# A change to a kernel

A Trainium2 kernel in raw Bass. Each change is traced through the code before it is run; then its result is given, and at the end why.

## The inputs

The reference program's inputs, by name, type and shape:

~~~text
x: float32 [2, 256, 256]
ctx_1024: float32 [2, 4096, 256]
mask_1x1xSxS2_bk1: bool [1, 1, 256, 4096]
L0_xattn_w_q: float32 [256, 256]
L0_xattn_b_q: float32 [256]
L0_xattn_w_k: float32 [256, 256]
L0_xattn_b_k: float32 [256]
L0_xattn_w_v: float32 [256, 256]
L0_xattn_b_v: float32 [256]
L0_xattn_w_o: float32 [256, 256]
L0_xattn_b_o: float32 [256]
L0_attn_Wq: float32 [256, 256]
L0_attn_Wk: float32 [256, 256]
L0_attn_Wv: float32 [512, 256]
L0_attn_Wg: float32 [512, 256]
L0_attn_Wo: float32 [256, 512]
L0_attn_gnorm_w: float32 [128]
L0_ffn_gate_w: float32 [256, 8]
L0_ffn_gate_b: float32 [8]
L0_ffn_expert_w: float32 [8, 256, 256]
L0_ffn_expert_b: float32 [8, 256]
~~~

## The kernel

This version passes the check below. Parts that the changes do not touch are left out, as marked.

~~~python
from contextlib import ExitStack, contextmanager
import numpy as np
import concourse.bass as bass
from concourse import mybir
F32 = mybir.dt.float32
BF16 = mybir.dt.bfloat16
I32 = mybir.dt.int32
U8 = mybir.dt.uint8
U16 = mybir.dt.uint16
ALU = mybir.AluOpType
ACT = mybir.ActivationFunctionType
AXX = mybir.AxisListType.X
AXXY = mybir.AxisListType.XY
P = 128
NB = 2
NQ = 256
D = 256
NKEY = 4096
NBLK = NKEY // P
NH, DK = 16, 16
QT = NQ // P
TT = NB * QT
KIN = D // P
KB = 7
CH = KB * P
HC = CH // 2
G = 4
NG = NH // G
STAGES = NB * NG
E1 = DK + 1
PADV = 32
# ... lines 32 to 38 left out
NPROD = len(K_PART)
MROW = NPROD * DK
COLS = 32
KROWS = MROW + 4
HF = P // DK
HIDDEN = -1e30
FLOOR_NEG = 1e20
ALL_HIDDEN = QT * (P // 2) * 257
RH, RDK, RDV = 4, 64, 128
NV = RH * RDV
NE = 8
# ... lines 50 to 53 left out
TILES = QT * G
NT = STAGES * TILES
NU = STAGES * KB
NVP = 4
PROBS = 6
# ... lines 59 to 62 left out
FIRST_TILES = 10
def tile_steps():
    out = []
    for m in range(NT):
        st, i = divmod(m, TILES)
# ... lines 68 to 71 left out
        else:
            out.append(KB * (st - 1) - 4 + KB * i // TILES)
    return out
# ... lines 75 to 85 stand in the diff
A0, QB, S0, OB, XB = 0, 2, 4, 6, 7
XB_USES = [("rows", 0)]
for n_ in range(NU):
    XB_USES += [("out", OUT_AT[n_])] if n_ in OUT_AT else []
# ... lines 90 to 98 stand in the diff
       "combined": STAGES, "hide_ready": 1, "pad_taken": 1, "masks_loaded": 32, "ctx_loaded0": 16, "ctx_loaded1": 16,
       "mrows_loaded0": 8 * STAGES, "mrows_loaded1": 8 * STAGES,
       "k_stacked0": 96, "k_stacked1": 96, "k_stacked2": 96, "k_stacked3": 96,
       "dve_chain": DVE_CHAIN}
# ... lines 103 to 109 stand in the diff
SIDE_AT = {what: n for n, what in enumerate(SIDES)}
TB, SIDE = 0, 2
AT_BANKS = (0, 1, 5, 6)
TWO_BANKS = 6
# ... lines 114 to 119 stand in the diff
    def __init__(self, sems, it, loop):
        self.sems, self.it, self.loop = sems, it, loop
        self.ring = GENERAL_RING if loop else RING
# ... lines 123 to 125 left out
    def at(self, name, n):
        return self.sems[name], (self.it * PER[name] + n if self.loop else n)
    def key(self, name, n):
        if self.loop:
            return self.at(name, n + 1)
# ... lines 131 to 145 stand in the diff
    with ExitStack() as ctx:
# ... lines 147 to 151 left out
        identb = sb("identb", [P, P], BF16)
# ... lines 153 to 156 left out
        xnT = sb("xnT", [P, KIN, TT * P])
        wq = sb("wq", [P, KIN, D])
        wk = sb("wk", [P, KIN, D])
# ... lines 160 to 163 left out
        bk = sb("bk", [P, KIN])
# ... lines 165 to 175 left out
        blocks = sb("blocks", [P, NBLK])
# ... lines 177 to 193 left out
        x1 = mask_room[:, 0:TT * D].rearrange("p (t c) -> p t c", t=TT)
        x2 = mask_room[:, TT * D:2 * TT * D].rearrange("p (t c) -> p t c", t=TT)
        ctxT = sb("ctxT", [P, NB, KIN, CH])
# ... lines 197 to 201 left out
        k_full = sb("k_full", [P, 2, CH])
        kpart = sb("kpart", [P, KIN, 3, CH], BF16)
        kstack = sb("kstack", [P, NB, NH, CH], BF16)
        qstack = sb("qstack", [P, NH, NB, NQ], BF16)
        vals = sb("vals", [P, NB, KB, VROW])
        prob = sb("prob", [P, PROBS, 2 * NQ])
# ... lines 208 to 214 left out
        mpart = sb("mpart", [P, 2, QT, 4, G], BF16)
# ... lines 216 to 222 left out
        nwts = sb("nwts", [P, TT, NE])
# ... lines 224 to 226 left out
        wT = sb("wT", [NE, TT, P])
# ... lines 228 to 248 left out
        w_exp = [ctx_room[:, 0:NE * D].rearrange("p (e n) -> p e n", e=NE),
                 kpart_room[:, 0:2 * NE * D].bitcast(F32).rearrange("p (e n) -> p e n", e=NE)]
# ... lines 251 to 264 left out
        bank = ctx.enter_context(nc.psum_tensor("bank", [P, 8, 512], F32))
        xbank_b = bank[:, XB, :].bitcast(BF16)
# ... lines 267 to 276 left out
        only = Chunk({n: sem(n) for n in [*(n for n in PER if n not in LOOP_ONLY), *("first_k_" + n for n in ("hi", "taken", "mid", "cut"))]}, 0, False)
# ... lines 278 to 292 left out
        def _(sp):
# ... lines 294 to 326 left out
            def load_rows(c, st):
                b, g = divmod(st, NG)
                sp.wait_ge(*c.at("mrows_ready", st + 1))
                sp.dma_start(qstack[MROW:KROWS, G * g:G * g + G, b, :], mrows[:, st % 2, :]).then_inc(c[f"mrows_loaded{st % 2}"], 16)
            def late_weights():
                sp.dma_start(w_ret[:, :, :], a["w_ret"].rearrange("(c p) n -> p c n", p=P)).then_inc(s["late_loaded"], 16)
                sp.dma_start(w_reto[:, :, :], a["w_reto"].rearrange("(c p) n -> p c n", p=P)).then_inc(s["late_loaded"], 16)
# ... lines 334 to 363 left out
            with sp.If(fast > 0):
# ... lines 365 to 383 stand in the diff
                stack_second_batch()
# ... lines 385 to 455 left out
                pool.tensor_copy(kpart[:, f, 0, :], full).then_inc(c["k_hi"], 1)
# ... lines 457 to 459 left out
                pool.tensor_tensor(full, full, kpart[:, f, 0, :], ALU.subtract).then_inc(c["k_rest"], 1)
# ... lines 461 to 463 left out
                pool.tensor_copy(kpart[:, f, 1, :], full).then_inc(c["k_mid"], 1)
# ... lines 465 to 467 left out
                pool.tensor_tensor(kpart[:, f, 2, :], full, kpart[:, f, 1, :], ALU.subtract).then_inc(c["k_cut"], 1)
# ... lines 469 to 542 left out
        def _(pe):
# ... lines 544 to 558 left out
            def queries(n):
# ... lines 560 to 563 left out
                out = bank[:, S0 + 1, f * NQ:(f + 1) * NQ] if b else bank[:, QB + f, 0:NQ]
                for i in range(KIN):
                    mm = pe.matmul(out, wq[:, i, f * P:(f + 1) * P], xnT[:, i, b * NQ:(b + 1) * NQ], start=(i == 0), stop=(i == KIN - 1),
# ... lines 567 to 575 stand in the diff
                return c.at("max_read", n + 1)
            def take_pair(c, kind, n):
                at = c.ring_at[kind, n]
                if at >= 2:
                    if c.loop:
                        settle(pe)
                    pe.wait_ge(*release(c, *c.ring[at - 2]))
                return c.pair(kind, n)
            def keys_half(c, n, h):
                b, f = divmod(n, KIN)
                if c.loop:
                    settle(pe)
                if n == 0 and h == 0 and not c.loop:
                    pe.wait_ge(s["ctx_half"], 16)
# ... lines 590 to 606 stand in the diff
                        mm = pe.matmul(out[:, (k - blocks[0]) * D:(k - blocks[0] + 1) * D], ctxT[:, b, i, k * P:(k + 1) * P], wv[:, i, :],
                                       start=(i == 0), stop=(i == KIN - 1))
                mm.then_inc(c["v_ready"], 1)
            def values(c, n):
                if n == 0:
                    pe.wait_ge(s["wv_loaded"], 16)
                if n >= 2:
                    pe.wait_ge(*c.at("v_evac", n - 1))
# ... lines 615 to 621 stand in the diff
                qt, j = divmod(i, G)
# ... lines 623 to 651 left out
            def take_last_bank(c, kind, st):
                n = XB_AT[kind, st]
                if n:
                    if c.loop:
                        settle(pe)
                    kind, st = XB_USES[n - 1]
                    pe.wait_ge(*c.at("mrows_ready" if kind == "rows" else "combined", st + 1))
# ... lines 659 to 665 left out
            def first_rows():
                pe.wait_ge(*only.at("max_cut", 1))
                pe.wait_ge(*only.at("v_evac", NVP))
                pe.wait_ge(s["odd_counted"], 1)
                pe.wait_ge(s["ident_ready"], 16 + 1)
                for half_, where in enumerate((XB, OB)):
                    for hh in range(2):
                        for qt in range(QT):
                            mm = pe.matmul(bank[MROW:KROWS, where, hh * NQ + qt * P:hh * NQ + (qt + 1) * P],
# ... lines 675 to 686 stand in the diff
                pe.wait_ge(*c.at("outT_ready", st + 1))
                take_last_bank(c, "out", st)
                for qt in range(QT):
                    mm = pe.transpose(bank[:, XB, qt * P:(qt + 1) * P], outT[:, st % 2, qt * P:(qt + 1) * P], ident[:, :])
                mm.then_inc(c["out_turned"], 1)
            def scores(c, u, jj):
# ... lines 693 to 707 stand in the diff
                        for j4 in range(0, P, COLS):
                            mm = pe.matmul(out[j4:j4 + COLS, hh * NQ:(hh + 1) * NQ], kstack[0:KROWS, b, h, kt * P + j4:kt * P + j4 + COLS],
                                           qstack[0:KROWS, h, b, :], start=True, stop=True, tile_position=(0, j4), skip_group_check=True)
# ... lines 711 to 713 left out
                if c.loop:
                    mm = pe.matmul(out, identb[:, :], hide_k[:, kt, :].unsqueeze(1).to_broadcast([P, 2, NQ]),
                                   start=False, stop=True, skip_group_check=True)
                mm.then_inc(c["score_ready"], 1)
            def weighted(c, u):
                st, kt = divmod(u, KB)
                b, g = divmod(st, NG)
                if kt == 0 and st:
                    pe.wait_ge(*c.at("outT_ready", st))
                pe.wait_ge(*c.at("prob_ready", 2 * u + 2))
                for j in range(G):
                    e = (G * g + j) * E1
                    mm = pe.matmul(bank[32 * j:32 * j + PADV, OB, 0:NQ], vals[:, b, kt, e:e + PADV],
                                   prob[:, (2 * u + j // 2) % PROBS, (j % 2) * NQ:(j % 2 + 1) * NQ], start=(kt == 0), stop=(kt == KB - 1),
                                   tile_position=(0, 32 * j), skip_group_check=True)
                mm.then_inc(c["prob_used"], 1)
            def steps(c):
                for n in range(NU):
# ... lines 732 to 743 left out
                    for m in tiles:
# ... lines 745 to 766 stand in the diff
            turns, sides = [], []
            def turn(kind, t, out, src, blocks, width=P):
                assert TURNS[len(turns)] == (kind, t)
                before = len(turns) - 1 if len(turns) < TWO_BANKS else len(turns)
                if before > 0:
                    pe.wait_ge(s["turn_taken"], before)
                for f in range(blocks):
                    mm = pe.transpose(out[:, f * P:(f + 1) * P], src[:, f * width:(f + 1) * width], ident[:, :])
                mm.then_inc(s["turned"], 1)
                turns.append((kind, t))
            def taken(kind, t):
# ... lines 778 to 787 stand in the diff
                for c in range(KIN):
                    mm = pe.matmul(bank[:, AT_BANKS[t], 0:D], xnT[:, c, t * P:(t + 1) * P], wo[:, c, :], start=(c == 0), stop=(c == KIN - 1))
                mm.then_inc(s["o_ready"], 1)
# ... lines 791 to 793 left out
            def turn_xn(kind, t):
                pe.wait_ge(s[kind + "_ready"], t + 1)
                turn(kind, t, bank[:, turn_bank(kind, t), :], xn[:, t, :], KIN)
            def project_ret(t, m, halves=(0, 1)):
                taken("n2", t)
                if t:
                    pe.wait_ge(s[("rope_read", "v_taken", "gated_ready")[m]], t)
                for c in halves:
                    mm = pe.matmul(bank[:, 2 + m, :], xnT[:, c, t * P:(t + 1) * P], w_ret[:, c, m * 512:(m + 1) * 512],
                                   start=(c == 0), stop=(c == KIN - 1))
                if KIN - 1 in halves:
                    mm.then_inc(s["proj_ready"], 1)
            def turn_first_half():
                pe.wait_ge(s["late_loaded"], 16 * 10)
# ... lines 808 to 835 stand in the diff
                project_ret(0, 2, (1,))
                attention_out(2)
# ... lines 838 to 859 left out
                def ret_values(r):
# ... lines 861 to 869 left out
                    pe.matmul(late_, w[:, P:2 * P], v_tok[:, 2 * b, cols], start=True, stop=False)
# ... lines 871 to 883 stand in the diff
                    pe.wait_ge(s["rope_read"], TT)
                    out = side("ro", t)
                    for c in range(4):
                        mm = pe.matmul(out[:, 0:D], yT[:, c, t * P:(t + 1) * P], w_reto[:, c, :], start=(c == 0), stop=(c == 3))
                    mm.then_inc(s["side_ready"], 1)
                def turn_y(t):
                    pe.wait_ge(s["y_ready"], RH * (t + 1))
                    turn("y", t, bank[:, TB, :], y_tok[:, t, :], 4)
                def logits(t):
# ... lines 893 to 896 left out
                    mm.then_inc(s["side_ready"], 1)
                def pair(t, pr, halves=(0, 1)):
                    m = t * (NE // 2) + pr
                    if m >= len(PAIR_BANKS) and 0 in halves:
                        pe.wait_ge(s["pair_read"], 2 * (m - len(PAIR_BANKS) + 1))
                    for c in halves:
                        mm = pe.matmul(bank[:, PAIR_BANKS[m % 4], :], xnT[:, c, t * P:(t + 1) * P],
                                       w_exp[c][:, 2 * pr:2 * pr + 2, :], start=(c == 0), stop=(c == KIN - 1),
# ... lines 905 to 928 stand in the diff
                pair(0, 0)
# ... lines 930 to 949 left out
                pair(2, 0)
                logits(3)
# ... lines 952 to 964 stand in the diff
                shown = shown_late.rearrange("p t k -> p (t k)")
# ... lines 966 to 973 left out
            def odd_sums():
                pe.wait_ge(s["early_summed"], 2)
                pe.wait_ge(s["uneven"], 1)
# ... lines 977 to 984 stand in the diff
            values(only, 0)
# ... lines 986 to 1014 left out
            with pe.If(fast < 1):
# ... lines 1016 to 1023 left out
                with each_window(pe, count) as c:
                    for n in range(NB * KIN):
# ... lines 1026 to 1032 stand in the diff
                    turn_rows(c, 0)
                    steps(c)
# ... lines 1035 to 1037 left out
                turn_at(0)
                turn_at(1)
# ... lines 1040 to 1046 stand in the diff
            act.dma_start(ident[:, :], a["ident"]).then_inc(s["ident_ready"], 16)
            act.dma_start(bk[:, :], a["bk"]).then_inc(s["bias_loaded"], 16)
# ... lines 1049 to 1052 left out
            act.copy(identb[:, :], ident[:, :]).then_inc(s["ident_ready"], 1)
# ... lines 1054 to 1065 left out
            def turn_out(b):
                act.wait_ge(s["xnT_ready"], b + 1)
                act.copy(xnT[:, :, b * NQ:(b + 1) * NQ], bank[:, S0, :].rearrange("p (f q) -> p f q", f=KIN)).then_inc(s["xnT_evac"], 1)
# ... lines 1069 to 1075 left out
            def queries_out(n):
# ... lines 1077 to 1079 left out
                act.activation(q_rest[:, n, :], src, ACT.Identity, bias=bq4[:, f:f + 1]).then_inc(s["q_taken"], 1)
            def keys_half_out(c, n, h):
                f = n % KIN
                act.wait_ge(*c.at("k_ready", 2 * n + h + 1))
                if c.loop:
                    settle(act)
                if n >= 2 and h == 0:
# ... lines 1087 to 1105 stand in the diff
            def rows_out(c, st):
                act.wait_ge(*c.at("rows_turned", st + 1))
                if st >= 2:
                    if c.loop:
# ... lines 1110 to 1115 stand in the diff
                    settle(act)
                    act.wait_ge(*c.at("scaled", st - 3))
                act.activation(alpha[:, st % 4, :], mdiff[:, st % 2, :], ACT.Exp).then_inc(c["alpha_ready"], 1)
            def outputs_out(c, st):
                act.wait_ge(*c.at("prob_used", KB * (st + 1)))
                if st >= 2:
                    if c.loop:
                        settle(act)
                    act.wait_ge(*c.at("out_turned", st - 1))
                act.copy(outT[:, st % 2, :], bank[:, OB, 0:NQ]).then_inc(c["outT_ready"], 1)
            def exps(c, n):
                u, jj = divmod(n, 2)
# ... lines 1128 to 1131 left out
                    act.wait_ge(*c.at("prob_used", u - 2))
# ... lines 1133 to 1154 stand in the diff
                            old_weight(c, ROWS_AT[n])
                outputs_out(c, STAGES - 1)
            takes = TURNS[:2 * QT]
            def take_turn(kind, t, out, src, **how):
                assert TURNS[len(takes)] == (kind, t)
                act.wait_ge(s["turned"], len(takes) + 1)
                act.activation(out, src, ACT.Identity if "bias" in how else ACT.Copy, **how).then_inc(s["turn_taken"], 1)
                takes.append((kind, t))
# ... lines 1163 to 1168 left out
            def tail_of_all():
# ... lines 1170 to 1177 left out
                def take_qk(t):
                    take_turn("qk", t, qkT[:, :, t * P:(t + 1) * P], bank[:, TB, :].rearrange("p (f q) -> p f q", f=4))
                def squares_of(t):
                    act.wait_ge(s["ret_ready"], RH * (t // QT + 1))
                    if t >= 2:
                        act.wait_ge(s["sq_ready"], RH * (t - 1))
# ... lines 1184 to 1186 left out
                def take_y(t):
                    take_turn("y", t, yT[:, :, t * P:(t + 1) * P], bank[:, TB, :].rearrange("p (f q) -> p f q", f=4), scale=gn[:, 0:1])
                def gate_exp(t):
# ... lines 1190 to 1196 stand in the diff
                    if t:
                        take_qk(t - 1)
# ... lines 1199 to 1202 left out
                take_qk(TT - 2)
# ... lines 1204 to 1211 stand in the diff
                take_xn("n3", 0)
                take_xn("n3", 1)
# ... lines 1214 to 1221 left out
                take_xn("n3", 2)
                take_xn("n3", 3)
# ... lines 1224 to 1235 stand in the diff
            count_hidden()
            keys_out(only, 1)
# ... lines 1238 to 1263 left out
            with act.If(fast < 1):
                act.wait_ge(s["pad_spread"], 1)
                act.copy(pads[:, :], bank[:, OB, 0:NCH]).then_inc(s["pad_copied"], 1)
                act.wait_ge(s["more_ready"], 2)
                count = act.value_load(n_windows[0:1, 0:1], min_val=1, max_val=NCH)
                with each_window(act, count) as c:
# ... lines 1270 to 1276 stand in the diff
                    old_weight(c, 0)
# ... lines 1278 to 1281 left out
        def _(dve):
            count = {"dve_pre": 0, "dve_post": 0, "roots": 0}
            def then(which, ins, wait=True):
# ... lines 1285 to 1318 left out
            dve.memset(mpart[:, :, :, 0, :], 1.0).then_inc(s["rows_of_one"], 1)
            dve.memset(qstack[MROW:KROWS, :, 0, :].bitcast(F32), TWO_ONES).then_inc(s["rows_of_one"], 1)
            first_layernorm(0)
            dve.wait_ge(s["bias_loaded"], 32)
            rest = k_full[:, 0, :]
            for h in range(2):
                part = slice(h * HC, (h + 1) * HC)
                if h:
# ... lines 1327 to 1333 stand in the diff
            dve.wait_ge(*only.key("k_mid", 0))
            dve.tensor_tensor(kpart[:, 0, 2, :], rest, kpart[:, 0, 1, :], ALU.subtract).then_inc(only["first_k_cut"], 1)
            part = qparts[0][:, :, 0:NQ]
            dve.wait_ge(s["q0_hi"], 1)
            dve.scalar_tensor_tensor(q_rest[:, 0, :], bank[:, QB, 0:NQ], bq4[:, 0:1], part[:, 0, :], ALU.add, ALU.subtract).then_inc(s["q0_taken"], 1)
            dve.wait_ge(s["q0_taken"], 1)
            dve.tensor_copy(part[:, 1, :], q_rest[:, 0, :]).then_inc(s["q0_mid"], 1)
# ... lines 1341 to 1400 left out
                dve.tensor_reduce(cneg[:, st % 2, i:i + 1], bank[:, pair:pair + 2, 0:HC], AXXY, ALU.max, negate=True).then_inc(c["max_read"], 1)
# ... lines 1402 to 1420 left out
                dve.tensor_tensor(mp[:, :, 3, :], mrest[:, :, :], mp[:, :, 2, :], ALU.subtract).then_inc(c["max_cut"], 1)
# ... lines 1422 to 1424 left out
            def combine(c, st):
                src = bank[:, XB, 0:NQ].rearrange("p (i e) -> p i e", e=PADV)[:, :, 0:E1]
                if c.loop:
# ... lines 1428 to 1430 left out
                    dve.tensor_tensor(acc[:, st, :, :], acc[:, st, :, :], src, ALU.add).then_inc(c["combined"], 1)
                else:
# ... lines 1433 to 1436 left out
                    dve.tensor_copy(acc[:, st, :, :], src).then_inc(c["combined"], 1)
            def steps(c):
# ... lines 1439 to 1452 stand in the diff
                        take_stream()
                combine(c, STAGES - 1)
                dve.wait_ge(*c.at("combined", STAGES))
# ... lines 1456 to 1462 left out
            def take_attention():
                dve.wait_ge(s["wo_loaded"], 32)
                for t in range(QT):
                    dve.wait_ge(s["turned"], TURN_AT["at", t] + 1)
                    src = bank[:, turn_bank("at", t), :]
                    dve.tensor_scalar(xnT[:, 0, t * P:(t + 1) * P], src[:, 0:P], bv[:, 0:1], None, ALU.add).then_inc(s["at_half"], 1)
                    dve.tensor_scalar(xnT[:, 1, t * P:(t + 1) * P], src[:, P:2 * P], bv[:, 1:2], None, ALU.add).then_inc(s["turn_taken"], 1)
# ... lines 1470 to 1480 left out
            def tail_of_all():
# ... lines 1482 to 1495 left out
                def rope_first(t):
                    if t >= 2:
                        dve.wait_ge(s["turned"], TURN_AT["qk", t - 2] + 1)
                    post(dve.tensor_tensor(rotated(t)[:, :, 0, :], c4[:, :, 0, :], s4[:, :, 1, :], ALU.subtract), False)
                def rope_second(t):
                    dve.tensor_tensor(rotated(t)[:, :, 1, :], c4[:, :, 1, :], s4[:, :, 0, :], ALU.add).then_inc(s["rope_ready"], 1)
# ... lines 1502 to 1513 left out
                def decay_weights(r):
                    dve.wait_ge(s["att_ready"], r + 1)
                    if r >= 2:
                        dve.wait_ge(s["ret_ready"], r - 1)
                    dve.tensor_tensor(attn[:, r % 2, :], bank[:, 5 + r % 2, 0:3 * P], decay[:, r % RH, :], ALU.mult).then_inc(s["att_done"], 1)
# ... lines 1519 to 1531 left out
                def second_stream(b, between=()):
                    tiles = range(QT * b, QT * b + QT)
# ... lines 1534 to 1540 stand in the diff
                def gate_logits(b):
                    tiles = range(QT * b, QT * b + QT)
                    both = slice(QT * b, QT * b + QT)
                    for t in tiles:
                        n_ = SIDE_AT["logit", t] + 1
                        dve.wait_ge(s["side_ready"], n_)
                        dve.tensor_tensor(glog[:, t, :], bank[:, SIDE, 0:NE], gb_row[:, :], ALU.add).then_inc(s["side_taken"], 1)
                    dve.wait_ge(s["side_taken"], n_)
                    dve.tensor_reduce(gmax[:, both], glog[:, both, :], AXX, ALU.max, negate=True).then_inc(s["neg_max"], 1)
                def gate_weights(b):
# ... lines 1551 to 1560 left out
                    dve.tensor_tensor(nwts[:, both, :], gexp[:, both, :], wide(3), ALU.mult).then_inc(s["w_ready"], 1)
                    dve.wait_ge(s["w_ready"], b + 1)
# ... lines 1563 to 1570 stand in the diff
                    n_ = SIDE_AT["bias", t] + 1
# ... lines 1572 to 1581 stand in the diff
                decay_weights(RH + 1)
                second_stream(0, [lambda: None, lambda: decay_weights(RH + 2), lambda: decay_weights(RH + 3)])
# ... lines 1584 to 1668 left out
~~~

## The check

Each version is built for the chip and then run in the instruction-level simulator with its race detector on. The run must end, and the outputs must be finite and agree with the reference within bounds. A version can fail by a data race, a semaphore race, a deadlock, NaN or inf, wrong values, a read of memory that it has not written, or a refusal by the build. The simulator fills memory that was never written with NaN and refuses most reads of bytes that still belong to an earlier tile.

## Change 1, to the kernel above

~~~diff
--- before.py
+++ after.py
@@ -75,11 +75,11 @@
 TILE_STEP = tile_steps()
 TILES_AT = {n: [m for m in range(NT) if TILE_STEP[m] == n] for n in range(-1, NU)}
 LAST_TILE = [TILE_STEP[st * TILES + TILES - 1] for st in range(STAGES)]
-ROWS_AT = {LAST_TILE[st] + (2 if st > 1 else 1): st for st in range(1, STAGES)}
-OUT_AT = {KB * (st + 1) + 1: st for st in range(STAGES - 1)}
-LATER = {1: ("v", 0), 3: ("v", 1), 5: ("v", 2), 7: ("v", 3), 12: ("k", 3), 14: ("kb", 3)}
+ROWS_AT = {LAST_TILE[st] + (1 if st == 1 else 3 if st == STAGES - 1 else 2): st for st in range(1, STAGES)}
+OUT_AT = {KB * (st + 1) + (2 if st == STAGES - 2 else 1): st for st in range(STAGES - 1)}
+LATER = {10: ("k", 3), 12: ("v", 0), 18: ("v", 1)}
 RING = [("k", 0)] + [("m", m) for m in range(FIRST_TILES)]
-GENERAL_RING = [("k", 0), ("k", 1), ("k", 2), ("k", 3)] + [("v", n) for n in range(NVP)] + [("m", m) for m in range(FIRST_TILES)]
+GENERAL_RING = [("k", 0), ("k", 1), ("k", 2), ("k", 3), ("v", 0), ("v", 1)] + [("m", m) for m in range(FIRST_TILES)]
 for n_ in range(NU):
     RING += [("m", m) for m in TILES_AT[n_]] + ([LATER[n_]] if n_ in LATER else [])
     GENERAL_RING += [("m", m) for m in TILES_AT[n_]]
@@ -90,9 +90,10 @@
     XB_USES += [("rows", ROWS_AT[n_])] if n_ in ROWS_AT else []
 XB_USES += [("out", STAGES - 1)]
 XB_AT = {what: n for n, what in enumerate(XB_USES)}
-AT_TURNED = 46
+LAST_STEPS = NU - 10
+assert LAST_STEPS > max(TILE_STEP)
 DVE_CHAIN = 5 * STAGES
-PER = {"k_ready": 8, "k_hi": 4, "k_rest": 4, "k_taken": 4, "k_mid": 4, "k_cut": 4, "v_ready": 2 * NVP, "v_evac": 2 * NVP,
+PER = {"k_ready": 8, "k_hi": 4, "k_rest": 4, "k_taken": 4, "k_mid": 4, "k_cut": 4, "v_ready": NVP + 2, "v_evac": NVP + 2,
        "max_ready": NT, "max_read": NT, "diff_ready": STAGES,
        "max_cut": STAGES, "alpha_ready": STAGES, "rows_turned": STAGES, "mrows_ready": STAGES, "score_ready": 2 * NU,
        "prob_ready": 2 * NU, "prob_used": NU, "outT_ready": STAGES, "out_turned": STAGES, "scaled": STAGES,
@@ -103,7 +104,7 @@
 LOOP_ONLY = ("diff_ready", "alpha_ready", "scaled", "hide_ready", "pad_taken", "masks_loaded")
 TURNS = [("at", 0), ("at", 1), ("n2", 0), ("n2", 1), ("at", 2), ("at", 3), ("qk", 0), ("n2", 2), ("qk", 1),
          ("n2", 3), ("qk", 2), ("qk", 3), ("y", 0), ("y", 1), ("n3", 0), ("n3", 1), ("w", 0),
-         ("y", 2), ("y", 3), ("w", 1), ("n3", 2), ("n3", 3), ("w", 2), ("w", 3)]
+         ("y", 2), ("y", 3), ("w", 1), ("n3", 2), ("n3", 3), ("w", 2)]
 SIDES = [("ro", 0), ("ro", 1), ("logit", 0), ("logit", 1), ("bias", 0), ("ro", 2), ("ro", 3), ("bias", 1),
          ("logit", 2), ("logit", 3), ("bias", 2), ("bias", 3)]
 TURN_AT = {what: n for n, what in enumerate(TURNS)}
@@ -114,6 +115,8 @@
 def turn_bank(kind, t):
     n = TURN_AT[kind, t]
     return n % 2 if n < TWO_BANKS else TB
+def side_bank(kind, t):
+    return RET_BANKS[0] if (kind, t) == ("ro", 1) else SIDE
 PAIR_BANKS = (5, 6, 1, 7)
 RET_BANKS = (1, 7, 3, 4)
 class Chunk:
@@ -131,15 +134,20 @@
         return self.at(name, n) if n else (self.sems["first_" + name], 1)
     def stacked(self, n):
         return self.at(f"k_stacked{n}", 96 if self.loop else 96 + 16)
+    def rows_carried(self, st):
+        return self.loop or 1 < st < STAGES - 1
     def rows_loaded(self, st):
-        n = st // 2 + 1 - (not self.loop)
-        return self.at(f"mrows_loaded{st % 2}", 16 * n) if n else self.at("mrows_ready", st + 1)
+        if not self.rows_carried(st):
+            return self.at("mrows_ready", st + 1)
+        return self.at(f"mrows_loaded{st % 2}", 16 * (st // 2 + self.loop))
     def pair(self, kind, n):
         return A0 + 2 * (self.ring_at[kind, n] % 2)
-    def key_bank(self, n, h):
-        if n in (1, 2) and not self.loop:
-            return S0 + h
-        return self.pair("kb" if n == 3 and h and not self.loop else "k", n) + h
+    def key_banks(self, n):
+        return S0 if n in (1, 2) and not self.loop else self.pair("k", n)
+    def score_bank(self, u, jj):
+        return (QB if u >= LAST_STEPS and u % 2 == 0 and not self.loop else S0) + jj
+    def lag(self, n):
+        return 2 if n >= LAST_STEPS and not self.loop else 1
     def value_bank(self, n):
         return (S0 if self.loop else OB) + n % 2
 def build(nc, a):
@@ -365,19 +373,19 @@
                 stack_second_batch()
                 stack_keys(only, 2)
                 stack_edges(2, only["k_stacked2"])
+                late_weights()
                 load_rows(only, 2)
-                late_weights()
-                load_rows(only, 3)
                 stack_keys(only, 3)
                 stack_edges(3, only["k_stacked3"])
                 late_constants()
+                load_rows(only, 3)
                 load_rows(only, 4)
                 sp.wait_ge(*only.key("k_taken", 3))
-                sp.wait_ge(*only.at("v_evac", 2 * NVP))
+                sp.wait_ge(*only.at("v_evac", NVP + 2))
                 sp.wait_ge(*only.stacked(2))
                 sp.wait_ge(*only.stacked(3))
                 late_experts()
-                for st in range(5, STAGES):
+                for st in range(5, STAGES - 1):
                     load_rows(only, st)
                 write_out()
             with sp.If(fast < 1):
@@ -567,9 +575,7 @@
                                    skip_group_check=True)
                 mm.then_inc(s["q_ready"], 1)
             def release(c, kind, n):
-                if kind == "k" and n == 3 and not c.loop:
-                    return s["k2_half"], 2
-                if kind in ("k", "kb"):
+                if kind == "k":
                     return c.key("k_taken", n)
                 if kind == "v":
                     return c.at("v_evac", NVP + n + 1)
@@ -590,17 +596,14 @@
                 else:
                     pe.wait_ge(*c.at(f"ctx_loaded{b}", 16))
                 for i in range(KIN):
-                    mm = pe.matmul(bank[:, c.key_bank(n, h), 0:HC], wk[:, i, f * P:(f + 1) * P], ctxT[:, b, i, h * HC:(h + 1) * HC],
+                    mm = pe.matmul(bank[:, c.key_banks(n) + h, 0:HC], wk[:, i, f * P:(f + 1) * P], ctxT[:, b, i, h * HC:(h + 1) * HC],
                                    start=(i == 0), stop=(i == KIN - 1))
                 mm.then_inc(c["k_ready"], 1)
             def keys(c, n):
-                if c.loop or n == 0:
+                if c.loop or n in (0, 3):
                     take_pair(c, "k", n)
                 for h in range(2):
                     keys_half(c, n, h)
-            def late_keys(kind):
-                take_pair(only, kind, 3)
-                keys_half(only, 3, int(kind == "kb"))
             def value_blocks(c, b, blocks, out):
                 for k in blocks:
                     for i in range(KIN):
@@ -615,7 +618,7 @@
                 value_blocks(c, 0, range(2 * n, min(2 * n + 2, KB)), bank[:, c.value_bank(n), :])
             def later_values(c, n):
                 pair = take_pair(c, "v", n)
-                value_blocks(c, 1, range(2 * n, min(2 * n + 2, KB)), bank[:, pair, :])
+                value_blocks(c, 1, range(4 * n, min(4 * n + 4, KB)), bank[:, pair:pair + 2, :].rearrange("p b k -> p (b k)"))
             def max_tile(c, m):
                 st, i = divmod(m, TILES)
                 b, g = divmod(st, NG)
@@ -675,12 +678,12 @@
                                            mpart[:, 0, qt, :, 2 * half_ + hh], identb[:, :], start=True, stop=True,
                                            tile_position=(0, MROW), skip_group_check=True)
                     mm.then_inc(only["rows_turned"] if half_ else s["rows_begun"], 1)
-            def second_rows():
-                pe.wait_ge(*only.at("max_cut", 2))
-                take_last_bank(only, "rows", 1)
+            def straight_rows(st):
+                pe.wait_ge(*only.at("max_cut", st + 1))
+                take_last_bank(only, "rows", st)
                 for j in range(G):
                     for qt in range(QT):
-                        mm = pe.transpose(xbank_b[MROW:KROWS, j * NQ + qt * P:j * NQ + (qt + 1) * P], mpart[:, 1, qt, :, j], identb[:, :],
+                        mm = pe.transpose(xbank_b[MROW:KROWS, j * NQ + qt * P:j * NQ + (qt + 1) * P], mpart[:, st % 2, qt, :, j], identb[:, :],
                                           tile_position=(0, MROW))
                 mm.then_inc(only["rows_turned"], 1)
             def turn_outputs(c, st):
@@ -693,15 +696,17 @@
                 st, kt = divmod(u, KB)
                 b, g = divmod(st, NG)
                 n = 2 * u + jj
-                if n >= 2:
-                    pe.wait_ge(*c.at("prob_ready", n - 1))
+                if u == LAST_STEPS and not c.loop:
+                    pe.wait_ge(*c.at("max_read", NT))
+                elif n >= 2:
+                    pe.wait_ge(*c.at("prob_ready", n + 1 - 2 * c.lag(u)))
                 elif c.loop:
                     pe.wait_ge(*c.at("v_evac", NVP))
                 elif jj == 0:
                     pe.wait_ge(s["k2_half"], 1)
                 else:
                     pe.wait_ge(*c.key("k_taken", 2))
-                out = bank[:, S0 + jj, :]
+                out = bank[:, c.score_bank(u, jj), :]
                 for hh in range(2):
                     h = G * g + 2 * jj + hh
                     if not c.loop:
@@ -745,22 +750,19 @@
                         max_tile(c, m)
                     if n in LATER and not c.loop:
                         kind, i = LATER[n]
-                        if kind == "v":
-                            later_values(c, i)
-                        else:
-                            late_keys(kind)
-                    if n:
+                        (keys if kind == "k" else later_values)(c, i)
+                    if n >= LAST_STEPS and not c.loop:
+                        last_steps(n)
+                    if n and not (n == LAST_STEPS and not c.loop):
                         if n == NU // NB + 1:
-                            pe.wait_ge(*c.at("v_evac", 2 * NVP))
-                        weighted(c, n - 1)
+                            pe.wait_ge(*c.at("v_evac", NVP + 2))
+                        weighted(c, n - c.lag(n))
                     if n in OUT_AT:
                         turn_outputs(c, OUT_AT[n])
-                    if n in ROWS_AT and ROWS_AT[n] == 1 and not c.loop:
-                        second_rows()
+                    if n in ROWS_AT and not c.rows_carried(ROWS_AT[n]):
+                        straight_rows(ROWS_AT[n])
                     elif n in ROWS_AT:
                         turn_rows(c, ROWS_AT[n])
-                    if not c.loop:
-                        last_steps(n)
                 if c.loop:
                     weighted(c, NU - 1)
                     turn_outputs(c, STAGES - 1)
@@ -778,10 +780,10 @@
                 pe.wait_ge(s["turn_taken"], TURN_AT[kind, t] + 1)
             def side(kind, t):
                 assert SIDES[len(sides)] == (kind, t)
-                if sides:
+                if sides and side_bank(kind, t) == SIDE:
                     pe.wait_ge(s["side_taken"], len(sides))
                 sides.append((kind, t))
-                return bank[:, SIDE, :]
+                return bank[:, side_bank(kind, t), :]
             def attention_out(t):
                 pe.wait_ge(s["wo_loaded"], 32)
                 taken("at", t)
@@ -808,28 +810,32 @@
                 turn_xn("n2", 0)
                 turn_xn("n2", 1)
             def last_steps(n):
-                if n == AT_TURNED:
-                    pe.wait_ge(*only.at("max_read", NT))
+                if n == LAST_STEPS + 2:
                     turn_at(0)
                     turn_at(1)
-                elif n in (AT_TURNED + 1, AT_TURNED + 2):
-                    attention_out(n - AT_TURNED - 1)
-                elif n == NU - 3:
+                elif n == LAST_STEPS + 4:
+                    attention_out(0)
+                elif n == LAST_STEPS + 5:
+                    attention_out(1)
+                elif n == NU - 2:
                     turn_first_half()
-                elif n == NU - 2:
+                elif n == NU - 1:
+                    pe.wait_ge(*only.at("prob_ready", 2 * NU - 3))
                     project_ret(0, 0, (0,))
-                elif n == NU - 1:
-                    project_ret(0, 0, (1,))
             def tail_of_all(c):
                 def turn_qk(t):
                     pe.wait_ge(s["rope_ready"], t + 1)
                     turn("qk", t, bank[:, TB, :], qk_rot[:, t % 2, :], 4)
                 if not c.loop:
+                    project_ret(0, 0, (1,))
+                    weighted(c, NU - 2)
+                    project_ret(0, 1, (0,))
                     weighted(c, NU - 1)
-                project_ret(0, 1, (0,))
-                if not c.loop:
+                    project_ret(0, 1, (1,))
                     turn_outputs(c, STAGES - 1)
-                project_ret(0, 1, (1,))
+                else:
+                    project_ret(0, 0)
+                    project_ret(0, 1)
                 project_ret(0, 2, (0,))
                 turn_at(2)
                 turn_at(3)
@@ -871,13 +877,16 @@
                     pe.matmul(late_, w[:, 2 * P:3 * P], v_tok[:, 2 * b + 1, cols],
                               start=False, stop=True).then_inc(s["ret_ready"], 1)
                 ret_scores(0)
-                for r in range(1, RH):
+                ret_scores(1)
+                project_ret(TT - 1, 0)
+                ret_values(0)
+                for r in range(2, RH):
                     ret_scores(r)
                     ret_values(r - 1)
                 ret_values(RH - 1)
-                for m in range(3):
-                    project_ret(TT - 1, m)
+                project_ret(TT - 1, 1)
                 turn_qk(TT - 1)
+                project_ret(TT - 1, 2)
                 ret_scores(RH)
                 def retention_out(t):
                     taken("y", t)
@@ -905,24 +914,32 @@
                                        skip_group_check=True)
                     if KIN - 1 in halves:
                         mm.then_inc(s["pair_ready"], 1)
+                def last_two():
+                    for i in range(2):
+                        m = TT * NE // 2 - 1 + i
+                        pe.wait_ge(s["pair_read"], 2 * (m - len(PAIR_BANKS) + 1))
+                        for c in range(KIN):
+                            mm = pe.matmul(bank[:, PAIR_BANKS[m % 4], 0:D], xnT[:, c, (TT - 1) * P:TT * P], w_exp[c][:, NE - 2 + i, :],
+                                           start=(c == 0), stop=(c == KIN - 1))
+                        mm.then_inc(s["pair_ready"], 1)
                 def turn_weights(t):
                     pe.wait_ge(s["w_ready"], t // QT + 1)
-                    turn("w", t, bank[0:NE, TB, :], nwts[:, t, :], 1, NE)
+                    turn("w", t, bank[0:NE, TB, :], nwts[:, t:t + (QT if t == QT else 1), :].rearrange("p t e -> p (t e)"), QT if t == QT else 1, NE)
                 def biases(t):
-                    taken("w", t)
+                    taken("w", min(t, QT))
                     out = side("bias", t)
                     pe.matmul(out[:, 0:D], wT[:, t, :], b_exp[:, :], start=True, stop=True).then_inc(s["side_ready"], 1)
+                ret_scores(RH + 1)
                 turn_y(0)
-                ret_scores(RH + 1)
                 turn_y(1)
                 retention_out(0)
+                retention_out(1)
                 ret_values(RH)
-                retention_out(1)
                 for r in range(RH + 2, NB * RH):
                     ret_scores(r)
                     ret_values(r - 1)
+                turn_xn("n3", 0)
                 ret_values(NB * RH - 1)
-                turn_xn("n3", 0)
                 turn_xn("n3", 1)
                 logits(0)
                 pe.wait_ge(s["att_done"], NB * RH)
@@ -952,13 +969,13 @@
                 pair(2, 1)
                 pair(2, 2)
                 turn_weights(2)
-                turn_weights(3)
                 biases(2)
                 pair(2, 3)
                 pair(3, 0)
                 biases(3)
-                for pr in range(1, 4):
-                    pair(3, pr)
+                pair(3, 1)
+                pair(3, 2)
+                last_two()
             def odd_late():
                 pe.wait_ge(*only.at("v_evac", NVP - 1))
                 pe.wait_ge(s["odd_ready"], 1)
@@ -977,8 +994,10 @@
                 pe.matmul(bank[0:1, OB, ODD_ALL:ODD_SUMS], minus[:, :], early_sums[:, :], start=True, stop=True,
                           skip_group_check=True).then_inc(s["odd_summed"], 1)
             pe.wait_ge(s["wk_loaded"], 16)
-            keys(only, 0)
+            take_pair(only, "k", 0)
+            keys_half(only, 0, 0)
             turn_first(0)
+            keys_half(only, 0, 1)
             queries(0)
             queries(1)
             keys(only, 1)
@@ -1026,7 +1045,7 @@
                         keys(c, n)
                     for n in range(NVP):
                         values(c, n)
-                    for n in range(NVP):
+                    for n in range(2):
                         later_values(c, n)
                     for m in range(FIRST_TILES):
                         max_tile(c, m)
@@ -1040,7 +1059,6 @@
                 attention_out(0)
                 attention_out(1)
                 turn_first_half()
-                project_ret(0, 0)
                 tail_of_all(c)
         @block.scalar
         def _(act):
@@ -1087,19 +1105,21 @@
                     act.wait_ge(*c.key("k_cut", n - 2))
                     if c.loop:
                         settle(act)
-                ins = act.activation(k_full[:, n % 2, h * HC:(h + 1) * HC], bank[:, c.key_bank(n, h), 0:HC], ACT.Identity, bias=bk[:, f:f + 1])
+                ins = act.activation(k_full[:, n % 2, h * HC:(h + 1) * HC], bank[:, c.key_banks(n) + h, 0:HC], ACT.Identity, bias=bk[:, f:f + 1])
                 if h:
                     ins.then_inc(c["k_taken"], 1)
-                elif n >= 2 and not c.loop:
+                elif n == 2 and not c.loop:
                     ins.then_inc(s["k2_half"], 1)
             def keys_out(c, n):
                 for h in range(2):
                     keys_half_out(c, n, h)
             def values_out(c, n):
                 act.wait_ge(*c.at("v_ready", n + 1))
-                b, i = divmod(n, NVP)
-                blocks = range(2 * i, min(2 * i + 2, KB))
-                src = bank[:, c.pair("v", i) if b else c.value_bank(i), :]
+                if n < NVP:
+                    b, blocks, src = 0, range(2 * n, min(2 * n + 2, KB)), bank[:, c.value_bank(n), :]
+                else:
+                    pair = c.pair("v", n - NVP)
+                    b, blocks, src = 1, range(4 * (n - NVP), min(4 * (n - NVP) + 4, KB)), bank[:, pair:pair + 2, :].rearrange("p b k -> p (b k)")
                 nk = len(blocks)
                 act.copy(vals[:, b, blocks[0]:blocks[0] + nk, 0:NH * E1].rearrange("p k (h e) -> p k h e", e=E1)[:, :, :, 0:DK],
                          src[:, 0:nk * D].rearrange("p (k h d) -> p k h d", k=nk, h=NH)).then_inc(c["v_evac"], 1)
@@ -1110,6 +1130,11 @@
                         settle(act)
                     act.wait_ge(*c.rows_loaded(st - 2))
                 act.copy(mrows[:, st % 2, :], xbank_b[0:4 * G, 0:NQ]).then_inc(c["mrows_ready"], 1)
+            def rows_straight_out(st):
+                b, g = divmod(st, NG)
+                act.wait_ge(*only.at("rows_turned", st + 1))
+                act.copy(qstack[MROW:KROWS, G * g:G * g + G, b, :], xbank_b[MROW:KROWS, :].rearrange("p (h q) -> p h q", h=G)
+                         ).then_inc(only["mrows_ready"], 1)
             def old_weight(c, st):
                 act.wait_ge(*c.at("diff_ready", st + 1))
                 if st >= 4:
@@ -1133,22 +1158,19 @@
                 if n == PROBS - 2:
                     act.wait_ge(s["q0_cut"], 1)
                     act.wait_ge(s["q_cut"], 3)
-                act.activation(prob[:, n % PROBS, :], bank[:, S0 + jj, :], ACT.Exp).then_inc(c["prob_ready"], 1)
+                act.activation(prob[:, n % PROBS, :], bank[:, c.score_bank(u, jj), :], ACT.Exp).then_inc(c["prob_ready"], 1)
             def steps(c):
                 for n in range(NU):
                     exps(c, 2 * n)
                     exps(c, 2 * n + 1)
                     if n in LATER and not c.loop:
                         kind, i = LATER[n]
-                        if kind == "v":
-                            values_out(c, NVP + i)
-                        else:
-                            keys_half_out(c, i, int(kind == "kb"))
-                    if n and n % KB == 0:
-                        outputs_out(c, n // KB - 1)
-                    if n in ROWS_AT and ROWS_AT[n] == 1 and not c.loop:
-                        act.wait_ge(*only.at("rows_turned", 2))
-                        act.copy(qstack[MROW:KROWS, G:2 * G, 0, :], xbank_b[MROW:KROWS, :].rearrange("p (h q) -> p h q", h=G)).then_inc(only["mrows_ready"], 1)
+                        (keys_out if kind == "k" else values_out)(c, i if kind == "k" else NVP + i)
+                    u = n + 1 - c.lag(n)
+                    if u and u % KB == 0:
+                        outputs_out(c, u // KB - 1)
+                    if n in ROWS_AT and not c.rows_carried(ROWS_AT[n]):
+                        rows_straight_out(ROWS_AT[n])
                     elif n in ROWS_AT:
                         rows_out(c, ROWS_AT[n])
                         if c.loop:
@@ -1190,7 +1212,8 @@
                     act.wait_ge(s["neg_max"], t // QT + 1)
                     act.activation(gexp[:, t, :], glog[:, t, :], ACT.Exp, bias=gmax[:, t:t + 1], accum_out=gsum[:, t:t + 1]).then_inc(s["exp_ready"], 1)
                 def take_weights(t):
-                    take_turn("w", t, wT[:, t, :], bank[0:NE, TB, 0:P])
+                    n = QT if t == QT else 1
+                    take_turn("w", t, wT[:, t:t + n, :], bank[0:NE, TB, 0:n * P].rearrange("e (t q) -> e t q", t=n))
                 take_at(2)
                 take_at(3)
                 for t in range(TT - 1):
@@ -1204,8 +1227,8 @@
                 squares_of(0)
                 squares_of(1)
                 take_v(TT - 1)
+                take_qk(TT - 1)
                 gate(TT - 1)
-                take_qk(TT - 1)
                 act.wait_ge(s["late_loaded"], 16 * 10)
                 take_y(0)
                 take_y(1)
@@ -1224,12 +1247,12 @@
                 gate_exp(2)
                 gate_exp(3)
                 take_weights(2)
-                take_weights(3)
             for h in range(2):
                 act.wait_ge(*only.at("k_ready", h + 1))
-                act.activation(kpart[:, 0, 0, h * HC:(h + 1) * HC], bank[:, only.key_bank(0, h), 0:HC], ACT.Identity,
+                act.activation(kpart[:, 0, 0, h * HC:(h + 1) * HC], bank[:, only.key_banks(0) + h, 0:HC], ACT.Identity,
                                bias=bk[:, 0:1]).then_inc(only["first_k_hi"] if h else s["k_half"], 1)
-            turn_out(0)
+                if h == 0:
+                    turn_out(0)
             queries_high()
             queries_out(1)
             first_row()
@@ -1270,7 +1293,7 @@
                     for n in range(NB * KIN):
                         keys_out(c, n)
                         settle(act)
-                    for n in range(2 * NVP):
+                    for n in range(NVP + 2):
                         values_out(c, n)
                         settle(act)
                     rows_out(c, 0)
@@ -1327,7 +1350,7 @@
                     dve.wait_ge(*only.key("k_hi", 0))
                 else:
                     dve.wait_ge(s["k_half"], 1)
-                ins = dve.scalar_tensor_tensor(rest[:, part], bank[:, only.key_bank(0, h), 0:HC], bk[:, 0:1], kpart[:, 0, 0, part], ALU.add, ALU.subtract)
+                ins = dve.scalar_tensor_tensor(rest[:, part], bank[:, only.key_banks(0) + h, 0:HC], bk[:, 0:1], kpart[:, 0, 0, part], ALU.add, ALU.subtract)
             ins.then_inc(only["first_k_taken"], 1)
             dve.wait_ge(*only.key("k_taken", 0))
             dve.tensor_copy(kpart[:, 0, 1, :], rest).then_inc(only["first_k_mid"], 1)
@@ -1439,14 +1462,14 @@
                 for n in range(NU):
                     for m in TILES_AT[n]:
                         take_maximum(c, m)
-                    if n == AT_TURNED - 3 and not c.loop:
+                    if n == LAST_STEPS and not c.loop:
                         dve.wait_ge(*c.at("combined", NG))
                         attention_tokens(0)
+                    if n == LAST_STEPS + 2 and not c.loop:
+                        take_attention()
                     if n in OUT_AT:
                         combine(c, OUT_AT[n])
-                    if n == AT_TURNED + 1 and not c.loop:
-                        take_attention()
-                    if n == AT_TURNED + 2 and not c.loop:
+                    if n == LAST_STEPS + 5 and not c.loop:
                         first_stream(0)
                         layernorms("dve_post", x1, range(QT), "n2_ready")
                     if n == NU - 2 and not c.loop:
@@ -1534,7 +1557,7 @@
                     for t in tiles:
                         n_ = SIDE_AT["ro", t] + 1
                         dve.wait_ge(s["side_ready"], n_)
-                        dve.tensor_tensor(x2[:, t, :], bank[:, SIDE, 0:D], x1[:, t, :], ALU.add).then_inc(s["side_taken"], 1)
+                        dve.tensor_tensor(x2[:, t, :], bank[:, side_bank("ro", t), 0:D], x1[:, t, :], ALU.add).then_inc(s["side_taken"], 1)
                     dve.wait_ge(s["side_taken"], n_)
                     dve.wait_ge(s["y_ready"], RH * QT * (b + 1))
                     layernorms("dve_post", x2, tiles, "n3_ready", between)
@@ -1563,8 +1586,12 @@
                 def add_experts(t, experts):
                     for e in experts:
                         m = t * (NE // 2) + e // 2
+                        lone = m == TT * NE // 2 - 1
+                        if lone:
+                            m += e % 2
                         dve.wait_ge(s["pair_ready"], m + 1)
-                        src = bank[:, PAIR_BANKS[m % 4], (e % 2) * D:(e % 2 + 1) * D]
+                        half_ = 0 if lone else e % 2
+                        src = bank[:, PAIR_BANKS[m % 4], half_ * D:(half_ + 1) * D]
                         dve.scalar_tensor_tensor(x_in[:, t, :], src, nwts[:, t, e:e + 1], x_in[:, t, :], ALU.mult, ALU.add).then_inc(s["pair_read"], 1)
                         dve.wait_ge(s["pair_read"], t * NE + e + 1)
                 def add_biases(t):
@@ -1572,10 +1599,14 @@
                     dve.wait_ge(s["side_ready"], n_)
                     dve.tensor_tensor(x_in[:, t, :], x2[:, t, :], bank[:, SIDE, 0:D], ALU.add).then_inc(s["side_taken"], 1)
                     dve.wait_ge(s["side_taken"], n_)
-                for r in range(RH):
-                    decay_weights(r)
+                decay_weights(0)
+                decay_weights(1)
                 rope_products(TT - 1)
-                norm_and_gate(0, [lambda: rope_first(TT - 1), lambda: rope_second(TT - 1)])
+                decay_weights(2)
+                rope_first(TT - 1)
+                decay_weights(3)
+                rope_second(TT - 1)
+                norm_and_gate(0)
                 dve.wait_ge(s["rope_ready"], TT)
                 gate_product(TT - 1)
                 decay_weights(RH)
~~~

### Trace

1. Hunks, in order.
 - ROWS_AT, OUT_AT, LATER and both rings: late keys and values are rescheduled, stage 7 rows and stage 6 output move, later values shrink from four trips to two.
 - LAST_STEPS = 46 replaces AT_TURNED; PER for v_ready and v_evac becomes 6; ("w", 3) leaves TURNS; `side_bank` is added.
 - Chunk: `rows_carried`, `rows_loaded`, `key_banks`, `score_bank`, `lag`.
 - SP: order of late_weights, load_rows and late_constants; stage 7 is no longer loaded by DMA.
 - PE: key 3 in one pair, values over two banks, `straight_rows`, scores in banks 2,3 or 4,5, weighted lag 2, last_steps, tail order, `last_two`, paired weight turn, split keys 0.
 - ACT and DVE: matching consumer changes.

2. Schedule numbers. NU = 56, NT = 64. The printed branch of tile_steps gives stage 7, i = 7: 42 - 4 + 6 = 44, so the assert 46 > 44 holds. Stages 2 to 6 have rows at 11, 18, 25, 32, 39 and stage 7 at 47. Outputs 0 to 5 are at 8, 15, 22, 29, 36, 43 and output 6 at 51. XB users therefore end out 5, rows 7, out 6, out 7, matching the issue order.

3. Does key 3 at step 10 share its pair safely? `take_pair` waits for the release of ring[at-2], the previous user of the same parity, and both halves go to `key_banks(n) + h`. The release is `c.key("k_taken", n)`, count 3; ACT increments it with the second half, after reading the first. k2_half is now raised once, and PE waits for 1. This closes.

4. Later values. Trip 0 covers blocks 0 to 3, trip 1 blocks 4 to 6. The flattened pair is 1024 fp32, and each 256-column output sits inside one bank. A second start in a bank clears bits, not data, and the first group there is already complete, so the Trainium skill's zero-region rule does no harm. ACT reads nk*256 columns and raises v_evac to 5, then 6; release counts and the `NVP + 2` waits on SP and PE agree. In the general ring, v0 is at position 4 and releases k2, and m0 at 6 releases v0.

5. Rows. The fast path's mrows_ready rises once per stage: straight for 1 and 7, rows_out for 2 to 6. rows_out(4) waits for mrows_loaded0 at 16 and rows_out(6) for 32, which load_rows(2) and (4) supply; range(5, 7) loads 5 and 6. Stage 7: PE at step 47 waits max_cut 8 and, for bank 7, combined 6, raised by DVE at step 43. ACT copies partitions MROW:KROWS to the same partitions of qstack, heads 12 to 15, b = 1. `rows_loaded(7)` names mrows_ready 8; the line in scores that calls it is left out.

6. Could SP now block itself? load_rows(3) stands after stack_keys(3) and late_constants. Key 3 is made at step 10, and rows 3 are needed by u = 21. The lines of late_constants are left out; nothing printed ties them to a later step.

7. Do the alternating score banks collide? u = 46 writes banks 2,3 after `max_read` NT = 64, so every max tile has been read. u = 47 writes 4,5 after prob_ready 92+jj, which includes index 90+jj, the u = 45 reader. u = 48 waits 94+jj, which includes the u = 46 reader. Each jj bank is drained before reuse.

8. Lag. Step 45 runs weighted(44), step 46 none, step 47 weighted(45), step 55 weighted(53), and the tail 54 and 55; none is lost. exps(48) waits prob_used 46, made by weighted(45) at step 47. ACT's outputs_out(6) falls at n = 50 and waits prob_used 49, made by weighted(48) in PE step 50. PE step 51 then waits outT_ready 7 before weighted(49). No cycle appears.

9. Last steps. DVE makes tokens at 46; PE turns them at 48 into banks 0 and 1; DVE takes them at 48; attention_out follows at 50 and 51. DVE at 51 performs combine(6), which needs PE step 51's turn_outputs, then first_stream, which needs o_ready from the same PE step, issued earlier. n2 turns at step 54 wait n2_ready, so banks 0 and 1 were read. At step 55, projection 0 writes bank 2 after prob_ready 109, which includes index 108, exactly u = 54, jj = 0. Bank 3 follows weighted(54), which waited 110; bank 4 follows weighted(55), which waited 112.

10. Tail order. PE runs scores 0, 1, projection (3,0), values 0, scores 2, values 1, scores 3. DVE's decay 2 needs ret_ready 1 and decay 3 needs ret_ready 2; both are issued before their scores. rope_second precedes norm_and_gate, so turn_qk(3) is fed. ACT takes v, then qk, then gate, as PE now issues them. rope_first reads c4 and s4; formerly norm_and_gate surrounded it, now decay_weights(2) stands before it and decay_weights(3) after it. Is rope_products complete? Its waits are left out, so the point stays unproved, with no visible removal.

11. Retention output 1 uses bank 1, the old retention bank of tile 0. `taken("y", 1)` follows y_ready 8, after DVE has finished the batch's normalisation. The skipped side wait is safe because bank 1 is not SIDE. logits(0) then waits side_taken 2, before pairs reuse bank 1. DVE reads through `side_bank("ro", t)`.

12. Does turning n3 0 ahead of ret_values(7) stall? DVE's decay(7) needs att_ready 8 and ret_ready 6, both issued earlier by PE, so n3_ready can come on either side.

13. Weights and experts. The paired turn makes two [8,128] blocks in bank 0, and ACT copies both to wT[:, 2:4, :]; biases(3) waits for ("w", 2). last_two: m = 15 in bank 7 waits pair_read 24, m = 16 in bank 5 waits 26. DVE reads experts 6 and 7 after pair_ready 16 and 17, from half 0 of banks 7 and 5. Counts and banks agree.

14. Beginning. PE: key half 0, turn_first(0), key half 1. ACT: half 0, turn_out(0), half 1. first_layernorm(0) precedes DVE's wait on k_half, so the order holds. In the general path, project_ret(0, 0) moves into the tail and is still run once.

15. Weighing. No printed line gives a fault. The riskiest access is the score write into banks 2,3 at u = 46, closed by `pe.wait_ge(*c.at("max_read", NT))`, with its later reuse by projection 0 closed by prob_ready 109. What remains is the unseen wait behind rope_first, a possible race, and late_constants, a possible stall. The forecast is a pass.

Verdict before the run: it passes the check (chance of passing: 80 in 100).

### Result

The version passed the check. It also gave the right result on a Trainium2 chip.

## Why change 1 passed

A near version failed with a data race:

~~~text
PsumBankConflict: PSUM bank conflict (core 0): PE WRITE(bank) and the earlier Activation READ(bank) both use PSUM bank 4, partitions 0-31, and nothing orders them: the earlier instruction is Activation instruction #140 and engine PE is only synchronized with Activation instructions through #139.
Prior Instruction I-5586 : ACT Activation wait:S[prob_used]>=42 out=[dt.float32@prob_set+2048:[[3072, 128], [1, 512]]] in=[dt.float32@bank_set+2048:[[4096, 128], [1, 512]], 0, 1, 0] func=ActivationFunctionType.Exp  update:S[prob_ready]++1
[cut]
~~~

From that version to this one:

~~~diff
--- before.py
+++ after.py
@@ -76,5 +76,5 @@
 TILES_AT = {n: [m for m in range(NT) if TILE_STEP[m] == n] for n in range(-1, NU)}
 LAST_TILE = [TILE_STEP[st * TILES + TILES - 1] for st in range(STAGES)]
-ROWS_AT = {LAST_TILE[st] + (2 if st > 1 else 1): st for st in range(1, STAGES)}
+ROWS_AT = {LAST_TILE[st] + (1 if st == 1 else 3 if st == STAGES - 1 else 2): st for st in range(1, STAGES)}
 OUT_AT = {KB * (st + 1) + (2 if st == STAGES - 2 else 1): st for st in range(STAGES - 1)}
 LATER = {10: ("k", 3), 12: ("v", 0), 18: ("v", 1)}
@@ -91,5 +91,6 @@
 XB_USES += [("out", STAGES - 1)]
 XB_AT = {what: n for n, what in enumerate(XB_USES)}
-LAST_STEPS = max(TILE_STEP) + 1
+LAST_STEPS = NU - 10
+assert LAST_STEPS > max(TILE_STEP)
 DVE_CHAIN = 5 * STAGES
 PER = {"k_ready": 8, "k_hi": 4, "k_rest": 4, "k_taken": 4, "k_mid": 4, "k_cut": 4, "v_ready": NVP + 2, "v_evac": NVP + 2,
~~~

The weak place is the switch at `u == LAST_STEPS`, where `scores` drops its wait on `prob_ready` and waits only for `max_read` NT = 64. That wait orders the readers of the maximum tiles and no exponential. It suffices only if this step writes a bank pair that no pending exponential reads.

`score_bank` returns QB (banks 2, 3) only for even u. `LAST_STEPS = NU - 10` gives 46, so u = 46 leaves banks 4 and 5, which u = 45 is still using. From u = 47 the wait at lag 2 covers the last reader of each bank.

In the near version, `LAST_STEPS = max(TILE_STEP) + 1` gives 45. Step u = 45 is odd and stays in banks 4 and 5, yet it has lost its `prob_ready` wait. The message names an `Exp` reading bank 4, waiting `prob_used` 42 and writing probability slot 4: that is u = 44, first half (42 = u - 2, 88 mod 6 = 4). PE is ordered only through Activation #139 and the reader is #140. The message does not name the PE write; by the code it is the u = 45 score matmul, since u = 46 writes banks 2 and 3 and u = 47 waits for `prob_ready` 91, which covers index 88. The other changed line only moves stage 7's rows from step 46 to 47, and those go to bank 7.

The deciding rule, that a PE write and an Activation read of one bank and quadrant need ordering, comes from the message and the PSUM page. The parity comes from the code.

The trace in hindsight. The forecast was right. Step 7 decided it: it put u = 46 in banks 2 and 3 behind `max_read`, though it did not say that this needs an even LAST_STEPS.

Step 7 has two false counts. "u = 47 writes 4,5 after prob_ready 92+jj": n = 94 + jj gives n + 1 - 4 = 91 + jj. "u = 48 waits 94+jj": the value is 93 + jj. Counts 91 + jj and 93 + jj still cover indices 90 + jj and 92 + jj, so its conclusion stands.

Step 5 is wrong to place the `rows_loaded(7)` call in a left-out line of `scores`: `scores` is printed in full down to its fast-path matmuls and has no such call, so the wait can only stand elsewhere, such as in the left-out lines 732 to 743 of PE's `steps`.

Steps 6 and 10 rested on left-out lines, in `late_constants` and before `rope_first`. The simulator run shows no stall and no race there; the chip run gave the right result.

To carry over. When a score loop changes to alternating PSUM bank pairs by step parity and its first step swaps the reader wait for another semaphore, check that this step's parity selects the pair which that semaphore frees. Then recount the later waits against the last reader of each bank.
